# Token-shift mix of the last batch taken straight from PSUM, with the tail's engine work reordered and rebalanced

A Trainium2 kernel in raw Bass, reviewed for correctness before it was run.

## The reference

~~~python
import numpy as np
import jax
import jax.numpy as jnp
def _softmax(x, axis=-1):
    return jax.nn.softmax(x, axis=axis)
def _gelu(x):
    return jax.nn.gelu(x, approximate=True)
def _silu(x):
    return jax.nn.silu(x)
def _sigmoid(x):
    return jax.nn.sigmoid(x)
def _layernorm(x, axis=-1, eps=1e-05):
    m = jnp.mean(x, axis=axis, keepdims=True)
    v = jnp.var(x, axis=axis, keepdims=True)
    return (x - m) / jnp.sqrt(v + eps)
def _scatter_add(tgt, idx, src, axis=0):
    return tgt.at[idx].add(src)
def _segment_sum(src, seg, n):
    return jax.ops.segment_sum(src, seg, n)
kernel_name = 'mk_flamingo_gated_d1_seqx_r4_4faa87'
def setup_inputs(seed: int=0):
    np.random.seed(seed)
    _w = jnp.asarray
    def _rec_inputs():
        import jax
        import jax.numpy as jnp
        _rk = jax.random.key(seed)
        x = 7.22e-05 + 1 * jax.random.normal(jax.random.fold_in(_rk, 1), (8, 512, 256), jnp.float32)
        _lenS = 512 - jax.random.randint(jax.random.fold_in(_rk, 7), (8,), 0, max(1, 512 // 4) + 1, jnp.int32)
        _lenS2 = 512 - jax.random.randint(jax.random.fold_in(_rk, 8), (8,), 0, max(1, 512 // 4) + 1, jnp.int32)
        _ctx_1024P = jax.random.normal(jax.random.fold_in(_rk, 11), (8, 16, 256), jnp.float32)
        _ctx_1024c = jax.random.dirichlet(jax.random.fold_in(_rk, 511), 0.3 * jnp.ones((16,), jnp.float32), (8, 512))
        _ctx_1024t = jnp.einsum('bsk,bkd->bsd', _ctx_1024c, _ctx_1024P)
        _ctx_1024t = _ctx_1024t * jax.lax.rsqrt(jnp.mean(jnp.square(_ctx_1024t)) + 1e-12) * 0.953939
        ctx_1024 = 4.13588e-05 + 0.999923 * (_ctx_1024t + 0.3 * jax.random.normal(jax.random.fold_in(_rk, 611), (8, 512, 256), jnp.float32))
        _g = jax.random.normal(jax.random.fold_in(_rk, 9001), (2, 1), jnp.float32)
        _g = jnp.sign(_g) * jnp.maximum(jnp.abs(_g), 1.0) + (_g == 0) * 1.0
        g_xattn = _g[0]
        g_ffn = _g[1]
        return (x, ctx_1024, g_xattn, g_ffn)
    x, ctx_1024, g_xattn, g_ffn = _rec_inputs()
    def _L0_xattn_setup():
        import jax, jax.numpy as jnp
        import numpy as np
        B, T, D, H = (4, 512, 256, 1024)
        S = 64
        EPS = 1e-05
        def _layer_norm(x, gamma, beta):
            mu = jnp.mean(x, axis=-1, keepdims=True)
            var = jnp.mean(jnp.square(x - mu), axis=-1, keepdims=True)
            return (x - mu) * jax.lax.rsqrt(var + EPS) * gamma + beta
        def _aft_local(emb, wq, bq, wk, bk, wv, bv, wo, bo, pos_bias):
            q = emb @ wq + bq
            k = emb @ wk + bk
            v = emb @ wv + bv
            idx = jnp.arange(T)
            mask = (jnp.abs(idx[:, None] - idx[None, :]) < S).astype(pos_bias.dtype)
            w = pos_bias * mask
            max_k = jnp.max(k, axis=1, keepdims=True)
            max_w = jnp.max(w, axis=1, keepdims=True)
            ek = jnp.exp(k - max_k)
            ew = jnp.exp(w - max_w)
            num = jnp.einsum('tj,bjd->btd', ew, ek * v)
            den = jnp.einsum('tj,bjd->btd', ew, ek)
            y = jax.nn.sigmoid(q) * num / den
            return y @ wo + bo
        key = jax.random.key(seed)
        ks = jax.random.split(key, 16)
        sd = 0.02
        return {'x': jax.random.normal(ks[0], (B, T, D), jnp.float32), 'pos_encod': jax.random.normal(ks[1], (B, T, D), jnp.float32), 'wq': jax.random.normal(ks[2], (D, D), jnp.float32) * sd, 'bq': jnp.zeros((D,), jnp.float32), 'wk': jax.random.normal(ks[3], (D, D), jnp.float32) * sd, 'bk': jnp.zeros((D,), jnp.float32), 'wv': jax.random.normal(ks[4], (D, D), jnp.float32) * sd, 'bv': jnp.zeros((D,), jnp.float32), 'wo': jax.random.normal(ks[5], (D, D), jnp.float32) * sd, 'bo': jnp.zeros((D,), jnp.float32), 'pos_bias': jax.random.normal(ks[6], (T, T), jnp.float32) * sd, 'gamma': jnp.ones((D,), jnp.float32), 'beta': jnp.zeros((D,), jnp.float32), 'w1': jax.random.normal(ks[7], (D, H), jnp.float32) * sd, 'b1': jnp.zeros((H,), jnp.float32), 'w2': jax.random.normal(ks[8], (H, D), jnp.float32) * sd, 'b2': jnp.zeros((D,), jnp.float32)}
    _L0_xattn_all = _L0_xattn_setup()
    _L0_xattn_in = {k: v for k, v in _L0_xattn_all.items() if k in ('wq', 'bq', 'wk', 'bk', 'wv', 'bv', 'wo', 'bo', 'pos_bias', 'gamma', 'beta', 'w1', 'b1', 'w2', 'b2')}
    del _L0_xattn_all
    def _L0_ffn_setup():
        import jax, jax.numpy as jnp
        import numpy as np
        DIM = 256
        def _reference_tuple_inner(x, W_r, W_k, W_v, mu_r, mu_k):
            B, T, C = x.shape
            x_prev = jnp.concatenate([jnp.zeros((B, 1, C), x.dtype), x[:, :-1, :]], axis=1)
            xr = mu_r * x + (1.0 - mu_r) * x_prev
            xk = mu_k * x + (1.0 - mu_k) * x_prev
            r = jax.nn.sigmoid(jnp.einsum('btc,dc->btd', xr, W_r))
            k = jnp.einsum('btc,dc->btd', xk, W_k)
            k_act = jnp.square(jax.nn.relu(k))
            out = r * jnp.einsum('btc,dc->btd', k_act, W_v)
            new_state = x[:, -1, :]
            return (out, new_state)
        key = jax.random.key(seed)
        ks = jax.random.split(key, 6)
        B, T, C = (8, 512, DIM)
        x = jax.random.normal(ks[0], (B, T, C), dtype=jnp.float32)
        s = 1.0 / np.sqrt(C)
        W_r = jax.random.uniform(ks[1], (C, C), jnp.float32, -s, s)
        W_k = jax.random.uniform(ks[2], (C, C), jnp.float32, -s, s)
        W_v = jax.random.uniform(ks[3], (C, C), jnp.float32, -s, s)
        mu_r = jax.random.uniform(ks[4], (C,), jnp.float32)
        mu_k = jax.random.uniform(ks[5], (C,), jnp.float32)
        return {'x': x, 'W_r': W_r, 'W_k': W_k, 'W_v': W_v, 'mu_r': mu_r, 'mu_k': mu_k}
    _L0_ffn_all = _L0_ffn_setup()
    _L0_ffn_in = {k: v for k, v in _L0_ffn_all.items() if k in ('W_r', 'W_k', 'W_v', 'mu_r', 'mu_k')}
    del _L0_ffn_all
    return {'x': x, 'ctx_1024': ctx_1024, 'g_xattn': g_xattn, 'g_ffn': g_ffn, 'L0_xattn_wq': _L0_xattn_in['wq'], 'L0_xattn_bq': _L0_xattn_in['bq'], 'L0_xattn_wk': _L0_xattn_in['wk'], 'L0_xattn_bk': _L0_xattn_in['bk'], 'L0_xattn_wv': _L0_xattn_in['wv'], 'L0_xattn_bv': _L0_xattn_in['bv'], 'L0_xattn_wo': _L0_xattn_in['wo'], 'L0_xattn_bo': _L0_xattn_in['bo'], 'L0_xattn_pos_bias': _L0_xattn_in['pos_bias'], 'L0_xattn_gamma': _L0_xattn_in['gamma'], 'L0_xattn_beta': _L0_xattn_in['beta'], 'L0_xattn_w1': _L0_xattn_in['w1'], 'L0_xattn_b1': _L0_xattn_in['b1'], 'L0_xattn_w2': _L0_xattn_in['w2'], 'L0_xattn_b2': _L0_xattn_in['b2'], 'L0_ffn_W_r': _L0_ffn_in['W_r'], 'L0_ffn_W_k': _L0_ffn_in['W_k'], 'L0_ffn_W_v': _L0_ffn_in['W_v'], 'L0_ffn_mu_r': _L0_ffn_in['mu_r'], 'L0_ffn_mu_k': _L0_ffn_in['mu_k']}
def reference(x, ctx_1024, g_xattn, g_ffn, L0_xattn_wq, L0_xattn_bq, L0_xattn_wk, L0_xattn_bk, L0_xattn_wv, L0_xattn_bv, L0_xattn_wo, L0_xattn_bo, L0_xattn_pos_bias, L0_xattn_gamma, L0_xattn_beta, L0_xattn_w1, L0_xattn_b1, L0_xattn_w2, L0_xattn_b2, L0_ffn_W_r, L0_ffn_W_k, L0_ffn_W_v, L0_ffn_mu_r, L0_ffn_mu_k):
    import jax
    import jax.numpy as jnp
    def _L0_xattn_ref(x, pos_encod, wq, bq, wk, bk, wv, bv, wo, bo, pos_bias, gamma, beta, w1, b1, w2, b2):
        import jax, jax.numpy as jnp
        import numpy as np
        B, T, D, H = (4, 512, 256, 1024)
        S = 64
        EPS = 1e-05
        def _layer_norm(x, gamma, beta):
            mu = jnp.mean(x, axis=-1, keepdims=True)
            var = jnp.mean(jnp.square(x - mu), axis=-1, keepdims=True)
            return (x - mu) * jax.lax.rsqrt(var + EPS) * gamma + beta
        def _aft_local(emb, wq, bq, wk, bk, wv, bv, wo, bo, pos_bias):
            q = emb @ wq + bq
            k = emb @ wk + bk
            v = emb @ wv + bv
            idx = jnp.arange(T)
            mask = (jnp.abs(idx[:, None] - idx[None, :]) < S).astype(pos_bias.dtype)
            w = pos_bias * mask
            max_k = jnp.max(k, axis=1, keepdims=True)
            max_w = jnp.max(w, axis=1, keepdims=True)
            ek = jnp.exp(k - max_k)
            ew = jnp.exp(w - max_w)
            num = jnp.einsum('tj,bjd->btd', ew, ek * v)
            den = jnp.einsum('tj,bjd->btd', ew, ek)
            y = jax.nn.sigmoid(q) * num / den
            return y @ wo + bo
        emb = x + pos_encod
        attn = _aft_local(emb, wq, bq, wk, bk, wv, bv, wo, bo, pos_bias)
        a = _layer_norm(attn + emb, gamma, beta)
        ff = jax.nn.relu(a @ w1 + b1) @ w2 + b2
        return _layer_norm(ff + a, gamma, beta)
    def _L0_ffn_ref(x, W_r, W_k, W_v, mu_r, mu_k):
        import jax, jax.numpy as jnp
        import numpy as np
        DIM = 256
        def _reference_tuple_inner(x, W_r, W_k, W_v, mu_r, mu_k):
            B, T, C = x.shape
            x_prev = jnp.concatenate([jnp.zeros((B, 1, C), x.dtype), x[:, :-1, :]], axis=1)
            xr = mu_r * x + (1.0 - mu_r) * x_prev
            xk = mu_k * x + (1.0 - mu_k) * x_prev
            r = jax.nn.sigmoid(jnp.einsum('btc,dc->btd', xr, W_r))
            k = jnp.einsum('btc,dc->btd', xk, W_k)
            k_act = jnp.square(jax.nn.relu(k))
            out = r * jnp.einsum('btc,dc->btd', k_act, W_v)
            new_state = x[:, -1, :]
            return (out, new_state)
        return _reference_tuple_inner(x, W_r, W_k, W_v, mu_r, mu_k)[0]
    x = x + jnp.tanh(g_xattn[0]) * _L0_xattn_ref(_layernorm(x, axis=-1), ctx_1024, L0_xattn_wq, L0_xattn_bq, L0_xattn_wk, L0_xattn_bk, L0_xattn_wv, L0_xattn_bv, L0_xattn_wo, L0_xattn_bo, L0_xattn_pos_bias, L0_xattn_gamma, L0_xattn_beta, L0_xattn_w1, L0_xattn_b1, L0_xattn_w2, L0_xattn_b2)
    x = x + jnp.tanh(g_ffn[0]) * _L0_ffn_ref(_layernorm(x, axis=-1), L0_ffn_W_r, L0_ffn_W_k, L0_ffn_W_v, L0_ffn_mu_r, L0_ffn_mu_k)
    return x
_drawn_inputs = setup_inputs
def setup_inputs(seed=0):
    import zlib
    import numpy as np
    out = dict(_drawn_inputs(seed))
    spreads = {'L0_xattn_bq': (0.0, 0.8),
     'L0_xattn_bk': (0.0, 2.0),
     'L0_xattn_bv': (0.0, 0.8),
     'L0_xattn_bo': (0.0, 0.409),
     'L0_xattn_gamma': (1.0, 0.2),
     'L0_xattn_beta': (0.0, 0.1),
     'L0_xattn_b1': (0.0, 0.449),
     'L0_xattn_b2': (0.0, 0.1)}
    factors = {'L0_xattn_wq': 8.0,
     'L0_xattn_wk': 8.0,
     'L0_xattn_wv': 6.059,
     'L0_xattn_wo': 5.14,
     'L0_xattn_pos_bias': 34.888,
     'L0_ffn_W_r': 5.358,
     'L0_ffn_mu_r': 8.0}
    for name, (base, spread) in spreads.items():
        noise = np.random.default_rng([zlib.crc32(name.encode()), seed]).standard_normal(out[name].shape)
        drawn = base * np.exp(spread * noise) if base else spread * noise
        out[name] = jnp.asarray(drawn.astype(out[name].dtype))
    for name, factor in factors.items():
        out[name] = (out[name] * factor).astype(out[name].dtype)
    return out
~~~

## The kernel before

This version passed the check below.

Parts that the change does not touch are left out, as marked.

~~~python
from contextlib import ExitStack
import concourse.bass as bass
from concourse import mybir
F32 = mybir.dt.float32
F32R = mybir.dt.float32r
ALU = mybir.AluOpType
ACT = mybir.ActivationFunctionType
AX_X = mybir.AxisListType.X
P = 128
BATCH = 8
T = 512
D = 256
H = 1024
BAND = 64
EPS = 1e-5
TT = T // P
DC = D // P
HC = H // P
NQ = HC // 2
PAIR = 1024
HD = 6
WIN = 2 * P
FAR = 64 + TT
FIRST_DVE = 2
SQ = 32
NB = P // SQ
FIRST_EK = 2
FIRST_MID = 1
FIRST_EMB = 3
NU = 8
C_BQ, C_BK, C_GAMMA, C_BETA, C_MUR, C_MUK, C_B1 = range(0, 7 * DC, DC)
C_GX = C_B1 + HC
C_GF = C_GX + 1
NVEC = C_GF + 1
# ... lines 35 to 38 left out
def flamingo_gated_block(nc, A_x, A_ctx, A_vec, A_rows, A_far, A_pos, A_wk, A_wq, A_wv, A_wo,
                         A_w1, A_w2, A_fk, A_fr, A_fv, out):
    ctx = ExitStack()
    with ctx:
        def sb(name, cols, dt=F32):
            return ctx.enter_context(nc.sbuf_tensor(name, [P, cols], dt))[:, :]
        def sem(name):
            return ctx.enter_context(nc.semaphore(name))
# ... lines 47 to 101 left out
        UNIT_STAGE = [0, 1, 0, 1, 2, 3, 2, 3]
        KINDS = ("head", "mid", "ff", "fin")
        VE = {"head": 2, "mid": 2, "ff": 1, "fin": 2}
# ... lines 105 to 112 left out
        ps = ctx.enter_context(nc.psum_tensor("ps", [P, 4 * PAIR], F32))
# ... lines 114 to 161 left out
        xk_done, xr_done, mu_k_done, mu_r_done = sem("xk_done"), sem("xr_done"), sem("mu_k_done"), sem("mu_r_done")
        xk_hi_done, xk_lo_done, xr_hi_done, xr_lo_done = (sem("xk_hi_done"), sem("xk_lo_done"), sem("xr_hi_done"),
                                                              sem("xr_lo_done"))
        fk_done, fr_done, fv_done = sem("fk_done"), sem("fr_done"), sem("fv_done")
        relu_k_done, sq_done, sq_hi_done, sq_lo_done, tanh_r_done = (sem("relu_k_done"), sem("sq_done"), sem("sq_hi_done"),
                                                                   sem("sq_lo_done"), sem("tanh_r_done"))
        gated_done, out_done = sem("gated_done"), sem("out_done")
        ek_landed, sums_landed, mid_landed, emb_landed, fin_landed = (sem("ek_landed"), sem("sums_landed"), sem("mid_landed"),
                                                                      sem("emb_landed"), sem("fin_landed"))
        room_filled, key_room_filled = sem("room_filled"), sem("key_room_filled")
        log_done, guess_done, inverse_done = sem("log_done"), sem("guess_done"), sem("inverse_done")
        key_room, sum_room, mid_room, emb_room, fin_room = (
            nc.dram_tensor(f"{k}_room", [P * n], F32, kind="Internal").ap()
            for k, n in (("key", PAIR), ("sum", DC * SQ), ("mid", PAIR), ("emb", PAIR), ("fin", PAIR)))
        last_norm_dve, last_sq_lo = sem("last_norm_dve"), sem("last_sq_lo")
        def after(eng, s, count):
            if not isinstance(count, int) or count > 0:
                eng.wait_ge(s, count)
        def most(count, top):
            return min(count, top) if isinstance(count, int) else count
        def has(n):
            return not isinstance(n, int) or 0 <= n < BATCH
        def f32(ap):
            return ap.bitcast(F32)
        def tile(ap, a, n=D):
            return ap[:, a * n:(a + 1) * n]
        def low(eng, dst, src, hi, ready, count, done):
            eng.wait_ge(ready, count)
            eng.tensor_tensor(dst, src, f32(hi), ALU.subtract).then_inc(done, 1)
        def xk_low(eng, n):
            low(eng, xk_lo, xk, xk_hi, xk_hi_done, DC * (n + 1), xk_lo_done)
# ... lines 193 to 204 left out
        fin_blocks, fin_square = xk, out_sb
        def by_squares(ap):
            return ap.rearrange("p (a x j) -> p x a j", a=NB, j=SQ)
        def by_columns(ap):
            return ap.rearrange("p (x a j) -> p x a j", a=NB, j=SQ)
        def keys_moved(n):
# ... lines 211 to 253 left out
        FIRST_LOG = 2
# ... lines 255 to 266 left out
                after(eng, w2_done, NQ * n + q - 1)
        def relu_pair(n, q):
            if is_last(n):
                return (0, 2, 1, 0)[q]
            if n == 0:
                return (0, 2, 0, 1)[q]
            return (0, 2, 1, 0)[q] if n == BATCH - 2 else (0, 2, 0, 0)[q]
        def value_pair(n):
            return 1 if n <= BATCH - 3 else 0
        def half(ap, h):
            return ap[:, PAIR // 2 * h:PAIR // 2 * (h + 1)]
        def chunk(ap, h, c):
            return half(ap, h)[:, D * c:D * (c + 1)]
        def xn_half(h, shift):
            return xn_t.rearrange("p (c t) -> p c t", c=DC)[:, :, 2 * P * h + shift:2 * P * (h + 1) + shift]
        last_delta_t, last_xk_t, last_xr_t, last_y = hid[0], hid[1], gate_q, y
        def fin_tiles(n):
            return TT - 1 if n == BATCH - 2 else TT // 2
        def x1_of(n):
            return emb[BATCH % 2] if is_last(n) else x1
        def run_steps(eng, step):
            for n in range(1, BATCH):
                step(n, n % 2)
        def ew_window(j):
            return pair(3)[:, j * WIN:j * WIN + width(j)]
        def band(ap, j):
            return ap[:, j * WIN:j * WIN + width(j)]
        block = ctx.enter_context(nc.Block())
        def rows_of(a, n):
            return a.rearrange("b (a p) d -> p b a d", p=P)[:, bass.ds(n, 1)]
        W1_UNITS = (2, 3)
        SQUARES = {0: (A_wk, A_wq), 1: (A_wv, A_wo), 6: (A_fk, A_fr), 7: (A_fv,)}
# ... lines 299 to 313 left out
        def _(sp):
# ... lines 315 to 326 left out
            def store(n):
                sp.wait_ge(out_done, n + 1)
                sp.dma_start(rows_of(out, n), out_sb.rearrange("p (b a d) -> p b a d", b=1, a=TT)).then_inc(out_stored, 16)
            def to_room(room, blocks):
# ... lines 331 to 351 left out
            def spread_mid(n):
# ... lines 353 to 355 left out
                sp.wait_ge(room_filled, mid_stored(n))
                sp.wait_ge(hid_lo_done, 2 * NQ * n)
                from_room(mid_square, mid_room, mid_landed)
            def store_emb(n):
# ... lines 360 to 379 left out
            load_unit(sp, 0)
            sp.dma_start(vec, A_vec).then_inc(vec_landed, 16)
            load_x(1)
            load_ctx(1, 1)
# ... lines 384 to 435 left out
        def _(pool):
            def stats(kind, n):
# ... lines 438 to 449 left out
                if kind != "ff":
                    pool.wait_ge(rs_done[kind], n + 1)
                    pool.tensor_tensor(nmr[kind], nm[kind], rs[kind], ALU.mult).then_inc(nmr_done[kind], 1)
            def with_row(dst, src, row, op, done):
                r = row.rearrange("p (o d) -> p o d", o=1).to_broadcast([P, TT, D])
                pool.tensor_tensor(dst.rearrange("p (a d) -> p a d", a=TT), src.rearrange("p (a d) -> p a d", a=TT), r, op
                                   ).then_inc(done, 1)
            def add_row(ap, row, done):
                with_row(ap, ap, row, ALU.add, done)
            def scale_a(n, p):
# ... lines 460 to 465 left out
            def unit_low(u):
                pool.wait_ge(w_hi_done, u + 1)
                pool.tensor_tensor(w_lo[u], stage[UNIT_STAGE[u]], f32(w_hi[u]), ALU.subtract).then_inc(w_lo_done[u], 1)
            def emb_plus_bo(n, p):
                pool.wait_ge(emb_turned, emb_turns(n))
# ... lines 471 to 528 left out
            def step(i, p):
# ... lines 530 to 538 left out
                if has(d):
                    emb_plus_bo(d, 1 - p)
                pool.wait_ge(xr_done, DC * (a + 1))
                y_low(pool, i)
                xk_low(pool, a)
                xr_low(pool, a)
                if has(e):
                    stats("head", e)
                stats("mid", i)
                sq_low(pool, a)
                if has(e):
                    make_emb(pool, e, p)
                scale_a(i, p)
                x_plus_beta(b)
                if has(d):
                    ek_low(pool, d)
                if is_last(i):
                    finish_a(i, p)
                stats("ff", b)
                stats("fin", b)
            run_steps(pool, step)
            def last_stats(kind, h):
                mvs = mv[kind].rearrange("p (a s) -> p s a", s=2)
                cols = slice(2 * h, 2 * h + 2)
                pool.wait_ge(mv_done[kind], TT * (BATCH - 1) + 2 * h + 2)
                pool.wait_ge(rs_done[kind] if kind == "ff" else nmr_done[kind], BATCH - 1)
                pool.tensor_tensor(ve[kind][:, cols], mvs[:, 1][:, cols], eps_col[:, cols], ALU.add).then_inc(ve_done[kind], 1)
                if kind == "fin":
                    pool.tensor_tensor(nm[kind][:, cols], mvs[:, 0][:, cols], minus_one[:, cols], ALU.mult
                                       ).then_inc(ve_done[kind], 1)
                pool.wait_ge(ve_done[kind], VE[kind] * (BATCH - 1 + h + 1))
                pool.wait_ge(*((norm_done["fin"], TT * (BATCH - 1)) if kind == "fin" else (x1_done, TT * (BATCH - 1))))
                pool.tensor_tensor(rs[kind][:, cols], ve[kind][:, cols], minus_half[:, cols], ALU.pow
                                   ).then_inc(rs_done[kind], 1)
                if kind == "fin":
                    pool.wait_ge(rs_done[kind], BATCH + h)
                    pool.tensor_tensor(nmr[kind][:, cols], nm[kind][:, cols], rs[kind][:, cols], ALU.mult
                                       ).then_inc(nmr_done["fin"], 1)
            a, b = BATCH - 2, BATCH - 1
            pool.wait_ge(norm_done["fin"], TT * (a + 1))
            x_plus_beta(b)
            xk_low(pool, a)
            last_stats("ff", 0)
            pool.wait_ge(x1_done, TT * b + 2)
            xr_low(pool, a)
            last_stats("fin", 0)
            last_stats("ff", 1)
            last_stats("fin", 1)
            pool.wait_ge(sq_hi_done, BATCH)
            pool.tensor_tensor(half(sq_lo, 0), half(last_xk_t, 0), f32(half(sq_hi, 0)), ALU.subtract).then_inc(sq_lo_done, 1)
        @block.vector
        def _(dve):
            def row_stats(kind, n, src, between=None):
                after(dve, mv_done[kind], TT * n)
                for a in range(TT):
                    dve.bn_stats(tile(st[kind], a, HD), tile(src, a)).then_inc(st_done[kind], 1)
                if between is not None:
                    between()
                dve.wait_ge(st_done[kind], TT * (n + 1))
                after(dve, ve_done[kind], VE[kind] * n)
                if kind == "ff":
                    after(dve, scaled_done, TT * n)
                dve.memset(held, 0.0)
                for a in range(TT):
# ... lines 603 to 606 left out
            def emb_low(n):
                dve.wait_ge(emb_hi_done, n + 1)
                dve.tensor_tensor(emb_lo, pair(0), f32(emb_hi), ALU.subtract).then_inc(emb_lo_done, 1)
            def key_max(n, src=1):
                dve.wait_ge(k_done, n + 1)
# ... lines 612 to 650 left out
            def keys_low(n):
                dve.wait_ge(ek_hi_done, n + 1)
                dve.tensor_tensor(ek_lo, pair(0), f32(ek_hi), ALU.subtract).then_inc(ek_lo_done, 1)
            def weigh_values(n):
                dve.wait_ge(val_done, n + 1)
# ... lines 656 to 660 left out
            def turn_key_squares(n):
# ... lines 662 to 664 left out
                for c in range(DC):
                    dve.transpose(ek_blocks.rearrange("p (b x c i) -> p c b x i", b=NB, x=TT, c=DC)[:, c],
                                  tile(ek_of(n), c, T).rearrange("p (x b i) -> p b x i", x=TT, b=NB)).then_inc(ek_turned, 1)
            def turn_squares(blocks, src, done):
                for c in range(DC):
                    dve.transpose(blocks.rearrange("p (b c x j) -> p c b x j", b=NB, x=TT, c=DC)[:, c],
                                  src.rearrange("p (x c b i) -> p c b x i", c=DC, x=TT, b=NB)[:, c]).then_inc(done, 1)
            def turn_mid_squares(n):
                dve.wait_ge(norm_done["mid"], TT * (n + 1))
# ... lines 674 to 688 left out
            def unit_low(u):
# ... lines 690 to 692 left out
                if u in W1_UNITS:
                    k = u - W1_UNITS[0]
                    dve.scalar_tensor_tensor(out=lo, in0=raw, scalar=vec[:, C_GAMMA + k:C_GAMMA + k + 1], in1=hi,
                                             op0=ALU.mult, op1=ALU.subtract).then_inc(w_lo_done[u], 1)
                else:
                    dve.tensor_tensor(lo, raw, hi, ALU.subtract).then_inc(w_lo_done[u], 1)
            def sums_low(n, part):
                dve.wait_ge(sums_hi_done, 2 * n + part + 1)
# ... lines 701 to 1000 left out
            def last_sum(h):
                dve.wait_ge(ff_half_done, BATCH + h)
                dve.wait_ge(a_rows_done, BATCH)
                dve.wait_ge(norm_done["mid"], TT * BATCH)
                dve.tensor_tensor(half(res, h), bank(3, h), half(a_rows[b % 2], h), ALU.add).then_inc(ff_sum_done, 1)
            def last_row_stats(kind, h, src):
                dve.wait_ge(mv_done[kind], TT * b)
# ... lines 1008 to 1021 left out
            def last_scale(h):
                dve.wait_ge(mv_done["ff"], TT * (BATCH - 1) + 2 * h + 2)
                dve.wait_ge(res_done, b)
                for t in (2 * h, 2 * h + 1):
                    dve.scalar_tensor_tensor(out=tile(x1_of(b), t), in0=tile(res, t), scalar=mv["ff"][:, 2 * t:2 * t + 1],
                                             in1=gamma_t, op0=ALU.subtract, op1=ALU.mult).then_inc(scaled_done, 1)
            def last_finish(h):
                dve.wait_ge(rs_done["ff"], BATCH + h)
                dve.wait_ge(x_beta_done, BATCH)
                for t in (2 * h, 2 * h + 1):
                    dve.wait_ge(scaled_done, TT * b + t + 1)
                    dve.scalar_tensor_tensor(out=tile(x1_of(b), t), in0=tile(x1_of(b), t), scalar=rs["ff"][:, t:t + 1],
                                             in1=tile(x_beta, t), op0=ALU.mult, op1=ALU.add).then_inc(x1_done, 1)
            def last_normalise(h):
                dve.wait_ge(mid_turned, mid_turns(BATCH - 1))
                dve.wait_ge(a_scaled_done, BATCH)
                dve.wait_ge(fin_turned, DC * b)
                dve.wait_ge(nmr_done["fin"], BATCH + h)
                t = 2 * h + 1
                dve.tensor_scalar(tile(norm, t), tile(x1_of(b), t), rs["fin"][:, t:t + 1], nmr["fin"][:, t:t + 1],
                                  ALU.mult, ALU.add).then_inc(last_norm_dve, 1)
            def last_difference(h):
                dve.wait_ge(xn_t_done, DC * (BATCH - 1) + h + 1)
                dve.wait_ge(hid_lo_done, 2 * NQ * BATCH)
                dve.tensor_tensor(half(last_delta_t, h).rearrange("p (c t) -> p c t", c=DC), xn_half(h, 1), xn_half(h, 0),
                                  ALU.subtract).then_inc(delta_done, 1)
            def last_mix(dst, mu, h, done):
                dve.wait_ge(delta_done, h + 1)
                for c in range(DC):
                    dve.scalar_tensor_tensor(out=chunk(dst, h, c), in0=chunk(last_delta_t, h, c),
                                             scalar=vec[:, mu + c:mu + c + 1], in1=xn_half(h, 0)[:, c], op0=ALU.mult, op1=ALU.add
                                             ).then_inc(done, 1)
            def last_mix_k(h):
                last_mix(last_xk_t, C_MUK, h, xk_done)
            def last_mix_r(h):
                dve.wait_ge(den_read, DC * BATCH)
                last_mix(last_xr_t, C_MUR, h, xr_done)
            def last_xk_low(h):
                dve.wait_ge(xk_hi_done, DC * (BATCH - 1) + h + 1)
                dve.tensor_tensor(half(xk_lo, h), half(last_xk_t, h), f32(half(xk_hi, h)), ALU.subtract
                                  ).then_inc(xk_lo_done, 1)
            def last_xr_low(h):
                dve.wait_ge(xr_hi_done, BATCH + h)
                dve.tensor_tensor(half(xr_lo, h), half(last_xr_t, h), f32(half(xr_hi, h)), ALU.subtract
                                  ).then_inc(xr_lo_done, 1)
            def last_square(h):
                dve.wait_ge(relu_k_done, BATCH + h)
                dve.tensor_tensor(half(last_xk_t, h), half(last_xk_t, h), bank(1, h), ALU.mult).then_inc(sq_done, 1)
            def last_gate(h):
                dve.wait_ge(fv_done, BATCH + h)
                dve.wait_ge(tanh_r_done, BATCH + h)
                dve.scalar_tensor_tensor(out=half(last_y, h), in0=half(last_y, h), scalar=1.0, in1=bank(3, h),
                                         op0=ALU.add, op1=ALU.mult).then_inc(gated_done, 1)
            def last_out(h):
                dve.wait_ge(gated_done, BATCH + h)
                dve.scalar_tensor_tensor(out=half(last_y, h), in0=half(last_y, h), scalar=gates[:, 1:2],
                                         in1=half(x1_of(b), h), op0=ALU.mult, op1=ALU.add).then_inc(out_done, 1)
            hidden_low(b, 2)
            hidden_low(b, 3)
            mix_k(a)
            mix_r(a)
            last_sum(0)
            last_ff_stats(0)
            last_scale(0)
            last_finish(0)
            last_fin_stats(0)
            last_sum(1)
            last_ff_stats(1)
            last_scale(1)
            last_normalise(0)
            last_finish(1)
            square(a)
            last_fin_stats(1)
            last_difference(0)
            last_normalise(1)
            last_mix_k(0)
            sq_low(dve, a)
            last_xk_low(0)
            last_mix_r(0)
            last_difference(1)
            last_mix_k(1)
            last_xr_low(0)
            last_xk_low(1)
            last_mix_r(1)
            last_square(0)
            last_xr_low(1)
            gate_ffn(a)
            last_square(1)
            make_out(a)
            dve.wait_ge(sq_hi_done, BATCH + 1)
            dve.tensor_tensor(half(sq_lo, 1), half(last_xk_t, 1), f32(half(sq_hi, 1)), ALU.subtract).then_inc(last_sq_lo, 1)
            for h in range(2):
                last_gate(h)
                last_out(h)
        @block.scalar
        def _(act):
            def normalise_tile(kind, src, a):
                act.activation(tile(x_in if kind == "head" else norm, a), tile(src, a), ACT.Identity, bias=nmr[kind][:, a:a + 1],
                               scale=rs[kind][:, a:a + 1]).then_inc(norm_done[kind], 1)
            def normalise(kind, n, src):
                if kind == "head":
                    after(act, emb_done, n)
                elif kind == "mid":
                    after(act, fin_turned, DC * (n - 1))
                else:
                    act.wait_ge(mid_turned, mid_turns(n + 1))
                    act.wait_ge(a_scaled_done, n + 2)
# ... lines 1129 to 1133 left out
            def unit_high(u):
                act.wait_ge(unit_landed[u], unit_count(u))
                n = unit_cols[u]
                if u in W1_UNITS:
                    k = u - W1_UNITS[0]
                    act.activation(w_hi[u][:, :n], stage[UNIT_STAGE[u]][:, :n], ACT.Identity,
                                   scale=vec[:, C_GAMMA + k:C_GAMMA + k + 1]).then_inc(w_hi_done, 1)
                else:
                    act.activation(w_hi[u][:, :n], stage[UNIT_STAGE[u]][:, :n], ACT.Copy).then_inc(w_hi_done, 1)
            def emb_high(n):
                if n < FIRST_EMB:
                    act.wait_ge(emb_turned, n + 1)
                    act.activation(emb_hi, pair(0), ACT.Copy).then_inc(emb_hi_done, 1)
                else:
                    act.wait_ge(v_done, n)
                    act.wait_ge(emb_landed, emb_moved(n))
                    act.activation(by_columns(emb_hi), by_squares(emb_square), ACT.Copy).then_inc(emb_hi_done, 1)
            def spread_first_keys():
                act.wait_ge(ek_turned, FIRST_EK + DC)
# ... lines 1153 to 1182 left out
            def guess(n):
                for c in range(DC):
                    act.wait_ge(den_done, DC * n + c + 1)
                    act.activation(tile(y, c, T), bank(1, c), ACT.Ln, scale=2.0).then_inc(log_done, 1)
                for c in range(DC):
                    act.wait_ge(log_done, logs(n) + c + 1)
                    act.activation(tile(y, c, T), tile(y, c, T), ACT.Exp, scale=-1.0).then_inc(guess_done, 1)
            def ek_high(n):
                after(act, wo_done, n)
                if n < FIRST_EK:
                    act.wait_ge(ek_turned, n + 1)
                    act.activation(ek_hi, pair(0), ACT.Copy).then_inc(ek_hi_done, 1)
                else:
                    act.wait_ge(ek_landed, keys_moved(n))
                    act.activation(by_columns(ek_hi), by_squares(ek_square), ACT.Copy).then_inc(ek_hi_done, 1)
            def sums_high(n, part):
                if part == 0 and n >= FIRST_EK:
# ... lines 1200 to 1204 left out
                if part == 0:
                    after(act, den_done, DC * n)
                act.activation(sums_r[part][0:FAR], raw[0:FAR], ACT.Copy).then_inc(sums_hi_done, 1)
            def ev_high(n):
                act.wait_ge(ev_done, n + 1)
                after(act, fv_done, n - 2)
                act.activation(ev_hi, val, ACT.Copy).then_inc(ev_hi_done, 1)
            def turned_copy(n):
                after(act, xr_done, DC * n)
                if n < BATCH - 2:
                    act.wait_ge(fin_landed, fin_moved(n))
                for c in range(DC):
                    o = c * (T + 1) + 1
                    if n == BATCH - 2:
                        act.wait_ge(fin_turned, DC * n + c + 1)
                        act.activation(xn_t[:, o:o + T], bank(2, c), ACT.Copy).then_inc(xn_t_done, 1)
                    else:
                        act.activation(by_columns(xn_t[:, o:o + T]), by_squares(fin_square)[:, TT * c:TT * (c + 1)], ACT.Copy
                                       ).then_inc(xn_t_done, 1)
            def scaled_copy(n, out, mu, done):
                for c in range(DC):
# ... lines 1226 to 1321 left out
            for j in range(TT):
                act.wait_ge(pos_turned, j // 2 + 1)
                act.activation(band(ew_hi, j), ew_window(j), ACT.Copy).then_inc(ew_hi_done, 1)
            ek_high(0)
            act.wait_ge(far_turned, 1)
            act.activation(far_c[0:FAR], bank(1, 1)[0:FAR], ACT.Copy).then_inc(far_hi_done, 1)
            sums_high(0, 0)
            normalise("head", 1, x_in)
            act.activation(tile_rows, far_in[:, 0:TT * FAR], ACT.Copy).then_inc(tile_rows_done, 1)
            ev_high(0)
            unit_high(2)
            unit_high(3)
            emb_high(1)
            sums_high(0, 1)
            act.activation(xk, pair(0), ACT.Copy).then_inc(emb_raw_done, 1)
            unit_high(4)
            unit_high(5)
# ... lines 1339 to 1415 left out
                a_high(i)
                hidden_high(i, 0)
                hidden_high(i, 1)
                hidden_high(i, 2)
                normalise("fin", b, x1)
            run_steps(act, step)
            a, b = BATCH - 2, BATCH - 1
            def last_normalise(h):
                act.wait_ge(mid_turned, mid_turns(BATCH - 1))
                act.wait_ge(a_scaled_done, BATCH)
                act.wait_ge(fin_turned, DC * b)
                act.wait_ge(nmr_done["fin"], BATCH + h)
                t = 2 * h
                act.activation(tile(norm, t), tile(x1_of(b), t), ACT.Identity, bias=nmr["fin"][:, t:t + 1],
                               scale=rs["fin"][:, t:t + 1]).then_inc(norm_done["fin"], 1)
            def last_turned_copy(h):
                act.wait_ge(xr_done, DC * b)
                act.wait_ge(fin_turned, DC * (BATCH - 1) + h + 1)
                act.activation(xn_half(h, 1), bank(3, h).rearrange("p (c t) -> p c t", c=DC), ACT.Copy).then_inc(xn_t_done, 1)
            def last_xk_high(h):
                act.wait_ge(fk_done, b)
                act.wait_ge(xk_done, DC * (b + h + 1))
                act.activation(half(xk_hi, h), half(last_xk_t, h), ACT.Copy).then_inc(xk_hi_done, 1)
            def last_xr_high(h):
                act.wait_ge(ff_half_done, BATCH + 1)
                act.wait_ge(xr_done, DC * (b + h + 1))
                act.activation(half(xr_hi, h), half(last_xr_t, h), ACT.Copy).then_inc(xr_hi_done, 1)
            def last_relu_k(h):
                act.wait_ge(fk_done, BATCH + h)
                act.wait_ge(xk_lo_done, BATCH + h)
                act.activation(half(last_xk_t, h), bank(1, h), ACT.Relu).then_inc(relu_k_done, 1)
            def last_square_high(h):
                act.wait_ge(fv_done, b)
                act.wait_ge(sq_done, BATCH + h)
                act.activation(half(sq_hi, h), half(last_xk_t, h), ACT.Copy).then_inc(sq_hi_done, 1)
            def last_tanh_r(h):
                act.wait_ge(y_lo_done, BATCH)
                act.wait_ge(fr_done, BATCH + h)
                act.activation(half(last_y, h), bank(2, h), ACT.Tanh, scale=0.5).then_inc(tanh_r_done, 1)
            hidden_high(b, 3)
            turned_copy(a)
            scaled_copies(a)
            mixed_high(a)
            mixed_r_high(a)
            relu_k(a)
            last_normalise(0)
            square_high(a)
            last_turned_copy(0)
            tanh_r(a)
            last_normalise(1)
            last_xk_high(0)
            last_turned_copy(1)
            last_xr_high(0)
            last_relu_k(0)
            last_xk_high(1)
            last_tanh_r(0)
            last_xr_high(1)
            last_square_high(0)
            last_relu_k(1)
            last_tanh_r(1)
            last_square_high(1)
        @block.tensor
        def _(pe):
            def mm(o, s, m, start, stop):
                return pe.matmul(o, s, m, start=start, stop=stop, skip_group_check=True)
            def turn(dst, src, done, by_chunk=False):
                for c in range(DC):
                    for a in range(TT):
                        last = pe.transpose(bank(dst, c)[:, a * P:(a + 1) * P],
                                            src[:, D * a + c * P:D * a + (c + 1) * P], ident)
                    if by_chunk or c == DC - 1:
                        last.then_inc(done, 1)
            def turn_back(dst, src, done):
                for a in range(TT):
                    for c in range(DC):
                        last = pe.transpose(tile(pair(dst), a)[:, c * P:(c + 1) * P],
                                            src[:, T * c + a * P:T * c + (a + 1) * P], ident)
                last.then_inc(done, 1)
            def unit(u, k):
                return w_hi[u][:, 512 * k:512 * (k + 1)], w_lo[u][:, 512 * k:512 * (k + 1)]
            def channels_out(dst, w, act_hi, act_lo, lo_ready, lo_count, done, hi_ready=None, hi_count=0):
                hi, lo = w
                for k in range(DC):
# ... lines 1499 to 1505 left out
                for c in range(DC):
                    for k in range(DC):
                        last = mm(bank(dst, c), hi[:, D * k + c * P:D * k + (c + 1) * P], tile(act_lo, k, T),
                                  False, k == DC - 1)
                last.then_inc(done, 1)
            def rows_out(dst, w, act_hi, act_lo, lo_ready, lo_count, done, half_done=None, between=None, split=False,
                         before_low=None):
                hi, lo = w
# ... lines 1514 to 1527 left out
                if half_done is None and not split:
# ... lines 1529 to 1531 left out
                    pe.wait_ge(lo_ready, lo_count)
                    low_part(range(TT)).then_inc(done, 1)
                else:
                    high_part(range(TT // 2))
# ... lines 1536 to 1541 left out
                    high_part(range(TT // 2, TT))
                    low_part(range(TT // 2, TT)).then_inc(done, 1)
            def relus_read(count):
                after(pe, hid_lo_done, 2 * count)
# ... lines 1546 to 1562 left out
            def near(dst, c, part, ew, first=False):
                for j in range(TT):
                    o = bank(dst, c)[:, window(j):window(j) + width(j)]
                    for w in ew:
                        mm(o, part[:, D * j + c * P:D * j + (c + 1) * P], band(w, j),
                           first and j == 0 and w is ew[0], False)
            def weigh(n, part, dst, hi, lo, lo_ready, done, between=None, ahead=None):
                near(dst, 0, hi, (ew_hi, ew_lo), True)
                if part == 0:
# ... lines 1572 to 1840 left out
            def add_last(q, h):
                _, hi, lo = hid_of(b, q)
                tiles = (2 * h, 2 * h + 1)
                pe.wait_ge(hid_hi_done, 2 * (NQ * b + q + 1))
                for t in tiles:
                    for c in range(2):
                        m = 2 * q + c
                        for w in (w_hi, w_lo):
                            mm(tile(pair(3), t), hi[:, T * c + t * P:T * c + (t + 1) * P], tile(w[4 + m // 4], m % 4),
                               q == 0 and t % 2 == 0 and c == 0 and w is w_hi, False)
                pe.wait_ge(hid_lo_done, 2 * (NQ * b + q + 1))
                for t in tiles:
                    for c in range(2):
# ... lines 1854 to 1858 left out
            def last_turn(h):
# ... lines 1860 to 1866 left out
                last.then_inc(fin_turned, 1)
            def last_keys(h):
                hi, lo = unit(6, 0)
                pe.wait_ge(xk_hi_done, DC * (BATCH - 1) + h + 1)
# ... lines 1871 to 1880 left out
                last.then_inc(fk_done, 1)
            def last_rows(o, w, act_hi, act_lo, h, lo_ready, lo_count, done):
                hi, lo = w
                for t in range(2):
# ... lines 1885 to 1889 left out
                for t in range(2):
                    for k in range(DC):
                        last = mm(tile(o, t), chunk(act_lo, h, k)[:, t * P:(t + 1) * P], tile(hi, k), False,
                                  t == 1 and k == DC - 1)
                last.then_inc(done, 1)
            def last_gates(h):
                pe.wait_ge(tanh_r_done, a + 1)
                pe.wait_ge(xr_hi_done, BATCH + h)
                last_rows(bank(2, h), unit(6, 1), xr_hi, xr_lo, h, xr_lo_done, BATCH + h, fr_done)
            def last_values(h):
# ... lines 1900 to 1905 left out
            relus_read(NQ * b)
            hidden(b, 2)
            relus_read(NQ * b + 1)
            hidden(b, 3)
            pe.wait_ge(ff_sum_done, DC * b)
            for h in range(2):
                for q in range(NQ):
                    add_last(q, h)
                    if h == 0 and q == 0:
                        turn_fin(a)
            ffn_k(a)
            ffn_r(a)
            last_turn(0)
            pe.wait_ge(sq_done, a + 1)
            ffn_v(a, turn_and_first_keys)
            last_gates(0)
            last_keys(1)
            last_gates(1)
            last_values(0)
            last_values(1)
_SHAPE = (BATCH, T, D)
def kernel(x, ctx_1024, g_xattn, g_ffn, L0_xattn_wq, L0_xattn_bq, L0_xattn_wk, L0_xattn_bk, L0_xattn_wv, L0_xattn_bv,
           L0_xattn_wo, L0_xattn_bo, L0_xattn_pos_bias, L0_xattn_gamma, L0_xattn_beta, L0_xattn_w1, L0_xattn_b1,
           L0_xattn_w2, L0_xattn_b2, L0_ffn_W_r, L0_ffn_W_k, L0_ffn_W_v, L0_ffn_mu_r, L0_ffn_mu_k):
    import numpy as np
    import concourse.bacc as bacc
    from concourse.bass_utils import run_bass_kernel_spmd
    def columns(v):
        return np.asarray(v).reshape(-1, P).T
    vec = np.concatenate([columns(v) for v in (L0_xattn_bq, L0_xattn_bk, L0_xattn_gamma, L0_xattn_beta,
                                               L0_ffn_mu_r, L0_ffn_mu_k, L0_xattn_b1)]
                         + [np.broadcast_to(np.asarray(g).reshape(1, 1), (P, 1)) for g in (g_xattn, g_ffn)], axis=1)
# ... lines 1938 to 1952 left out
    for name, a in named.items():
        a = np.ascontiguousarray(a)
        arrays[f"in_{name}"] = a
        args.append(nc.dram_tensor(f"in_{name}", a.shape, mybir.dt.from_np(a.dtype), kind="ExternalInput").ap())
    args.append(nc.dram_tensor("out_0", _SHAPE, F32, kind="ExternalOutput").ap())
# ... lines 1958 to 1961 left out
~~~

## The change

The tail of the last batch used to copy the transposed normalised rows to SBUF, form a difference and then mix. The new version lets ScalarE write the shifted rows already scaled by `1 - mu`, and lets VectorE form `mu * x + prev` in one instruction that reads x from `bank(3, h)`. This removes the difference step. The tail's instruction orders are rearranged so that the key half of the channel mix runs earlier, and GpSimd takes over one of the low-part subtractions of the receptance input.

~~~diff
--- before.py
+++ after.py
@@ -173,8 +173,9 @@
         key_room, sum_room, mid_room, emb_room, fin_room = (
             nc.dram_tensor(f"{k}_room", [P * n], F32, kind="Internal").ap()
             for k, n in (("key", PAIR), ("sum", DC * SQ), ("mid", PAIR), ("emb", PAIR), ("fin", PAIR)))
         last_norm_dve, last_sq_lo = sem("last_norm_dve"), sem("last_sq_lo")
+        prev_zero, prev_k_done, prev_r_done = sem("prev_zero"), sem("prev_k_done"), sem("prev_r_done")
         def after(eng, s, count):
             if not isinstance(count, int) or count > 0:
                 eng.wait_ge(s, count)
         def most(count, top):
@@ -278,9 +279,14 @@
         def chunk(ap, h, c):
             return half(ap, h)[:, D * c:D * (c + 1)]
         def xn_half(h, shift):
             return xn_t.rearrange("p (c t) -> p c t", c=DC)[:, :, 2 * P * h + shift:2 * P * (h + 1) + shift]
-        last_delta_t, last_xk_t, last_xr_t, last_y = hid[0], hid[1], gate_q, y
+        last_xk_t, last_xr_t, last_y = hid[1], gate_q, y
+        prev_r_rows = (a_rows[BATCH % 2], hid[0])
+        def prev_k(h, c, shift):
+            return xn_half(h, shift)[:, c]
+        def prev_r(h, c, shift):
+            return prev_r_rows[c][:, 2 * P * h + shift:2 * P * (h + 1) + shift]
         def fin_tiles(n):
             return TT - 1 if n == BATCH - 2 else TT // 2
         def x1_of(n):
             return emb[BATCH % 2] if is_last(n) else x1
@@ -552,8 +558,9 @@
                 x_plus_beta(b)
                 if has(d):
                     ek_low(pool, d)
                 if is_last(i):
+                    pool.wait_ge(out_done, i - 1)
                     finish_a(i, p)
                 stats("ff", b)
                 stats("fin", b)
             run_steps(pool, step)
@@ -583,8 +590,10 @@
             xr_low(pool, a)
             last_stats("fin", 0)
             last_stats("ff", 1)
             last_stats("fin", 1)
+            pool.wait_ge(xr_hi_done, BATCH + 1)
+            pool.tensor_tensor(half(xr_lo, 1), half(last_xr_t, 1), f32(half(xr_hi, 1)), ALU.subtract).then_inc(xr_lo_done, 1)
             pool.wait_ge(sq_hi_done, BATCH)
             pool.tensor_tensor(half(sq_lo, 0), half(last_xk_t, 0), f32(half(sq_hi, 0)), ALU.subtract).then_inc(sq_lo_done, 1)
         @block.vector
         def _(dve):
@@ -1039,24 +1048,20 @@
                 dve.wait_ge(nmr_done["fin"], BATCH + h)
                 t = 2 * h + 1
                 dve.tensor_scalar(tile(norm, t), tile(x1_of(b), t), rs["fin"][:, t:t + 1], nmr["fin"][:, t:t + 1],
                                   ALU.mult, ALU.add).then_inc(last_norm_dve, 1)
-            def last_difference(h):
-                dve.wait_ge(xn_t_done, DC * (BATCH - 1) + h + 1)
-                dve.wait_ge(hid_lo_done, 2 * NQ * BATCH)
-                dve.tensor_tensor(half(last_delta_t, h).rearrange("p (c t) -> p c t", c=DC), xn_half(h, 1), xn_half(h, 0),
-                                  ALU.subtract).then_inc(delta_done, 1)
-            def last_mix(dst, mu, h, done):
-                dve.wait_ge(delta_done, h + 1)
-                for c in range(DC):
-                    dve.scalar_tensor_tensor(out=chunk(dst, h, c), in0=chunk(last_delta_t, h, c),
-                                             scalar=vec[:, mu + c:mu + c + 1], in1=xn_half(h, 0)[:, c], op0=ALU.mult, op1=ALU.add
+            def last_mix(dst, mu, prev, h, ready, done):
+                dve.wait_ge(ready, DC * (h + 1))
+                for c in range(DC):
+                    dve.scalar_tensor_tensor(out=chunk(dst, h, c), in0=tile(bank(3, h), c),
+                                             scalar=vec[:, mu + c:mu + c + 1], in1=prev(h, c, 0), op0=ALU.mult, op1=ALU.add
                                              ).then_inc(done, 1)
             def last_mix_k(h):
-                last_mix(last_xk_t, C_MUK, h, xk_done)
+                dve.wait_ge(hid_lo_done, 2 * NQ * BATCH)
+                last_mix(last_xk_t, C_MUK, prev_k, h, prev_k_done, xk_done)
             def last_mix_r(h):
                 dve.wait_ge(den_read, DC * BATCH)
-                last_mix(last_xr_t, C_MUR, h, xr_done)
+                last_mix(last_xr_t, C_MUR, prev_r, h, prev_r_done, xr_done)
             def last_xk_low(h):
                 dve.wait_ge(xk_hi_done, DC * (BATCH - 1) + h + 1)
                 dve.tensor_tensor(half(xk_lo, h), half(last_xk_t, h), f32(half(xk_hi, h)), ALU.subtract
                                   ).then_inc(xk_lo_done, 1)
@@ -1084,33 +1089,32 @@
             last_ff_stats(0)
             last_scale(0)
             last_finish(0)
             last_fin_stats(0)
+            for ap in prev_r_rows:
+                dve.memset(ap[:, 0:1], 0.0).then_inc(prev_zero, 1)
             last_sum(1)
             last_ff_stats(1)
             last_scale(1)
             last_normalise(0)
             last_finish(1)
             square(a)
             last_fin_stats(1)
-            last_difference(0)
+            last_mix_k(0)
             last_normalise(1)
-            last_mix_k(0)
+            last_xk_low(0)
             sq_low(dve, a)
-            last_xk_low(0)
+            last_mix_k(1)
             last_mix_r(0)
-            last_difference(1)
-            last_mix_k(1)
-            last_xr_low(0)
             last_xk_low(1)
             last_mix_r(1)
+            last_xr_low(0)
             last_square(0)
-            last_xr_low(1)
+            last_square(1)
             gate_ffn(a)
-            last_square(1)
-            make_out(a)
             dve.wait_ge(sq_hi_done, BATCH + 1)
             dve.tensor_tensor(half(sq_lo, 1), half(last_xk_t, 1), f32(half(sq_hi, 1)), ALU.subtract).then_inc(last_sq_lo, 1)
+            make_out(a)
             for h in range(2):
                 last_gate(h)
                 last_out(h)
         @block.scalar
@@ -1427,12 +1431,20 @@
                 act.wait_ge(nmr_done["fin"], BATCH + h)
                 t = 2 * h
                 act.activation(tile(norm, t), tile(x1_of(b), t), ACT.Identity, bias=nmr["fin"][:, t:t + 1],
                                scale=rs["fin"][:, t:t + 1]).then_inc(norm_done["fin"], 1)
-            def last_turned_copy(h):
+            def last_prev_k(h):
                 act.wait_ge(xr_done, DC * b)
                 act.wait_ge(fin_turned, DC * (BATCH - 1) + h + 1)
-                act.activation(xn_half(h, 1), bank(3, h).rearrange("p (c t) -> p c t", c=DC), ACT.Copy).then_inc(xn_t_done, 1)
+                for c in range(DC):
+                    k = C_MUK - C_MUR + c
+                    act.activation(prev_k(h, c, 1), tile(bank(3, h), c), ACT.Copy, scale=one_less_mu[:, k:k + 1]
+                                   ).then_inc(prev_k_done, 1)
+            def last_prev_r(h):
+                act.wait_ge(prev_zero, 2)
+                for c in range(DC):
+                    act.activation(prev_r(h, c, 1), tile(bank(3, h), c), ACT.Copy, scale=one_less_mu[:, c:c + 1]
+                                   ).then_inc(prev_r_done, 1)
             def last_xk_high(h):
                 act.wait_ge(fk_done, b)
                 act.wait_ge(xk_done, DC * (b + h + 1))
                 act.activation(half(xk_hi, h), half(last_xk_t, h), ACT.Copy).then_inc(xk_hi_done, 1)
@@ -1458,23 +1470,25 @@
             mixed_high(a)
             mixed_r_high(a)
             relu_k(a)
             last_normalise(0)
+            last_prev_k(0)
             square_high(a)
-            last_turned_copy(0)
+            last_xk_high(0)
+            last_normalise(1)
+            last_prev_r(0)
+            last_prev_k(1)
             tanh_r(a)
-            last_normalise(1)
-            last_xk_high(0)
-            last_turned_copy(1)
+            last_xk_high(1)
+            last_prev_r(1)
             last_xr_high(0)
             last_relu_k(0)
-            last_xk_high(1)
+            last_xr_high(1)
+            last_relu_k(1)
+            last_square_high(0)
             last_tanh_r(0)
-            last_xr_high(1)
-            last_square_high(0)
-            last_relu_k(1)
+            last_square_high(1)
             last_tanh_r(1)
-            last_square_high(1)
         @block.tensor
         def _(pe):
             def mm(o, s, m, start, stop):
                 return pe.matmul(o, s, m, start=start, stop=stop, skip_group_check=True)
@@ -1917,10 +1931,10 @@
             ffn_r(a)
             last_turn(0)
             pe.wait_ge(sq_done, a + 1)
             ffn_v(a, turn_and_first_keys)
+            last_keys(1)
             last_gates(0)
-            last_keys(1)
             last_gates(1)
             last_values(0)
             last_values(1)
 _SHAPE = (BATCH, T, D)
~~~

## The check

The check is the build for the chip, then a run in the instruction-level simulator with its race detector on. The run must end, and the outputs must be finite and agree with the reference within bounds. The ways it can end:

A. it passes
B. a data race: two accesses to the same memory (SBUF, PSUM or DRAM) that nothing orders, a PSUM bank conflict among them
C. a semaphore race: a wait that different increments can meet, or an increment or clear that is not ordered with a wait and can change what the wait sees
D. deadlock or hang: instructions wait on each other for ever, whether the build finds the cycle, the simulator stops, or the run times out
E. NaN or inf turns up in an output or on the way
F. wrong values: finite, but they differ from the reference by more than the check allows
G. a read of memory that was never written or still holds another tile's data, or an access out of bounds
H. the build refuses the kernel: no space, an operand or instruction that the hardware rules do not allow, or a check of the builder such as low-precision accumulation
I. the chip stops the program with an error

## The review, before the run

Constants: BATCH = 8, DC = 2, a = 6, b = 7.

**PSUM `bank(3, h)`, now read by ScalarE and VectorE.** The Trainium skill's PSUM page counts two reads of one bank by different engines as a collision, so every pair needs an order.
- `last_mix_k(0)` waits for `prev_k_done` >= 2, so it follows `last_prev_k(0)`.
- `last_prev_r(0)` follows `last_xk_high(0)` on ScalarE, which waits for `xk_done` >= 16, the end of `last_mix_k(0)`.
- `last_mix_r(0)` waits for `prev_r_done` >= 2.
- Half 1 repeats the pattern with `prev_k_done` 4, `xk_done` 18 and `prev_r_done` 4.
- The bank is reused by `last_values`. That depends on the new squares, and `last_square_high(0)` sits behind `last_xr_high(1)`, which waits for `xr_done` >= 18. All mixes are then over. Safe.

**Previous-row buffers.**
- `prev_k` stays in `xn_t`, whose column 0 is the standing zero. `last_prev_k` keeps the `xr_done` >= 14 wait, so batch 6's mixes have finished reading.
- `prev_r` uses `a_rows[0]` and `hid[0]`. The memsets follow `last_sum(0)`, whose `ff_half_done` wait lies behind PE's wait for `hid_lo_done` >= 64. The raw hidden tile is therefore free.
- `a_rows[0]` was last needed by batch 6's sum, earlier on VectorE.
- ScalarE waits for `prev_zero` >= 2. Writes cover columns 1..512 and reads cover 0..511, so nothing unwritten is read.

**Formula.** `mu * x + (1 - mu) * x_prev` matches the reference. The index `C_MUK - C_MUR + c` gives 2 and 3, which fits a four-column `one_less_mu`. `tile(bank(3, h), c)` is 256 wide, like `chunk`.

**Deadlock.**
- `last_xk_low(0)` now precedes `sq_low(dve, a)`. It needs only `last_xk_high(0)`, which needs `last_mix_k(0)` and `fk_done` 7, so there is no cycle.
- `last_keys(1)` before `last_gates(0)` needs no gate result.
- The new `pool.wait_ge(out_done, i - 1)` needs `make_out(5)`. That must precede batch 6's writes to the single `x1`, hence any VectorE wait on the Pool statistics issued after it. No cycle found.

**Shared counter `xr_lo_done`: least trust.** Pool's `xr_low(pool, a)` brings it to 7. The old tail produced 8 and 9 both on VectorE, in order. Now VectorE's `last_xr_low(0)` adds one and Pool adds the other:
`pool.wait_ge(xr_hi_done, BATCH + 1)` followed by `.then_inc(xr_lo_done, 1)`.

PE's `last_gates(0)` waits for `xr_lo_done` >= 8, meaning half 0, and then reads half 0 of `xr_lo`. Something must therefore put Pool's increment after VectorE's.
- Pool's wait is released by `last_xr_high(1)`, which needs `xr_done` >= 18, that is `last_mix_r(1)`.
- On VectorE, `last_xr_low(0)` is issued after `last_mix_r(1)`.
- Between `last_xr_high(0)` and `last_xr_high(1)` ScalarE runs only `last_relu_k(0)`. It waits for `fk_done` 8 and `xk_lo_done` 8, both independent of `last_xr_low(0)`.

Pool can thus raise the counter from 7 to 8 while VectorE is still writing half 0. PE's wait for 8 can be met by either increment, and PE could read the old low part of half 0. `last_gates(1)` waits for 9 and is sound.

The wait of `last_gates(0)` on `xr_hi_done` >= 8 covers only the high part. Likely timing puts VectorE first, so values may come out right, but a race detector does not accept timing as order.

Elsewhere the same tail avoids this: `last_sq_lo` and `last_norm_dve` are separate semaphores because two engines split those halves. `sq_lo_done` itself is safe, since Pool's increment to 8 sits behind `fv_done` >= 7, which needs the 7 already reached.

Chances: A 8%, B 7%, C 79%, D 2%, E 0.5%, F 1%, G 1%, H 1%, I 0.5%.

Forecast: C

## The result

The version failed with a semaphore race.

~~~text
SemaphoreRace: Pool (I-906) increments semaphore 230:xr_lo_done from 8 to 9 and is not ordered after PE (I-6723)'s wait for it >= 8, which can be met by DVE (I-2458) (incremented it to 8) and also by this update: on hardware the wait may pass after either.
~~~

## Why

**The fault.** Two engines now raise one counter for two different halves, and PE's wait for the first half cannot tell them apart.

VectorE still does half 0 in `last_xr_low(0)`, which ends in `.then_inc(xr_lo_done, 1)`. The change removes `last_xr_low(1)` and gives half 1 to Pool:

`pool.wait_ge(xr_hi_done, BATCH + 1)`
`pool.tensor_tensor(half(xr_lo, 1), half(last_xr_t, 1), f32(half(xr_hi, 1)), ALU.subtract).then_inc(xr_lo_done, 1)`

PE reads half 0 in `last_gates(0)`, whose call of `last_rows` passes `xr_lo_done, BATCH + h`, that is 8. Before these two increments the counter stands at 7. In the run VectorE made it 8 and Pool made it 9. The tool objects that Pool's update is not ordered after PE's wait for 8 and could itself have met it.

**Why nothing orders them.** Pool is released at `xr_hi_done` 9, from `last_xr_high(1)`. VectorE's half is released at 8, from `last_xr_high(0)`. Between the two ScalarE runs only `last_relu_k(0)`, which needs `fk_done` 8 and `xk_lo_done` 8. Neither depends on `last_xr_low(0)` or on `last_gates(0)`. Pool could therefore lift the counter from 7 to 8 while VectorE is still writing half 0.

**A second move matters.** In the old ScalarE order `last_tanh_r(0)` stood before `last_xr_high(1)`. It waits for `fr_done` 8, which `last_gates(0)` raises. Under that order `xr_hi_done` 9, and so Pool's increment, would have come after PE's wait. Moving `last_xr_high(1)` ahead of `last_tanh_r(0)` removed that order. The old version did not need it, because VectorE made both increments in program order.

**Repair.** None is shown. The smallest one with a precedent in the version that passed is a semaphore of its own for Pool's half, as `last_sq_lo` and `last_norm_dve` are for VectorE's shares (not run):
- - declare `last_xr_lo = sem("last_xr_lo")` in place of `delta_done`, which the change leaves unused;
- end Pool's half-1 subtraction in `.then_inc(last_xr_lo, 1)`;
- in `last_gates(h)`, pass `xr_lo_done, BATCH` for h = 0 and `last_xr_lo, 1` for h = 1.

Only VectorE can then make `xr_lo_done` 8, so the wait means half 0. By reading, this cures the fault, because Pool's half-1 increment can no longer release PE's wait for half 0.

Two alternatives, also not run, need no new semaphore. `pool.wait_ge(xr_lo_done, BATCH)` before Pool's subtraction puts its increment after VectorE's. Putting `last_tanh_r(0)` back before `last_xr_high(1)` puts it after PE's wait, but delays half 1 until PE's first gates are done.

**Unrelated lines.** The mix straight from `bank(3, h)`, the `prev_*` semaphores and memsets, `pool.wait_ge(out_done, i - 1)` and the new place of `last_keys(1)` take no part in the message.

**Not settled.** The evidence does not show whether the rest of the tail passes once this is cured, or whether the outputs of this run were right.

## On a chip

The fault is real on a chip, though it needs unlucky timing. The Trainium skill's page "Trainium Architecture — The Big Picture" says that engines run in parallel and synchronise only through semaphores, so if Pool finished first PE could multiply by half 0 of `xr_lo` while it still holds older data or is half written, giving wrong low-order corrections without an error. In the simulated run VectorE came first, and nothing shown measures how often a chip would do otherwise.

## The review in hindsight

The review was right in cause and letter. The deciding step was to ask of `xr_lo_done` which engine makes each value. It counted 7 from Pool's earlier call, then 8 and 9 from two different engines, and set that against PE's wait for 8.

It then looked for an order and traced what releases Pool. It noted that "ScalarE runs only `last_relu_k(0)`" between the two high parts, and that this instruction's waits do not depend on `last_xr_low(0)`. That closed the way through ScalarE's order in which Pool could have been held back. It also foresaw that VectorE would probably come first, which is the order the tool reports.

One thing was left out. The review compared the new Pool increment with the old VectorE one, but did not compare the old and new ScalarE lists. There it would have seen that `last_tanh_r(0)`, with its wait for `fr_done` 8, used to stand ahead of `last_xr_high(1)`. The reordering is thus part of the cause, and undoing it is one of the ways to cure it.

## What to carry to other kernels

When part of a job moves to another engine, list for every semaphore it raises which engine makes each value, and check each wait for a value below the total. Where two engines share a counter, check what orders their increments, or whether every waiter needs all of them; where neither holds, give each engine its own semaphore. When instruction lists are reordered in the same change, check whether an instruction moved ahead of a wait that would have supplied the missing order.
